# Reworked SBUF budget and issue order for the fused conv kernel: fixed raw buffers, precomputed filter weights and factored input, shorter softmax rows, manual ordering of the opening

A Trainium2 kernel in Tile, reviewed for correctness before it was run.

## The reference

~~~python
import numpy as np
import jax
import jax.numpy as jnp
def _softmax(x, axis=-1):
    return jax.nn.softmax(x, axis=axis)
def _gelu(x):
    return jax.nn.gelu(x, approximate=True)
def _silu(x):
    return jax.nn.silu(x)
def _sigmoid(x):
    return jax.nn.sigmoid(x)
def _layernorm(x, axis=-1, eps=1e-5):
    m = jnp.mean(x, axis=axis, keepdims=True)
    v = jnp.var(x, axis=axis, keepdims=True)
    return (x - m) / jnp.sqrt(v + eps)
def _scatter_add(tgt, idx, src, axis=0):
    return tgt.at[idx].add(src)
def _segment_sum(src, seg, n):
    return jax.ops.segment_sum(src, seg, n)
kernel_name = 'mk_conv_seq_d2_conv_nchw256_8c8d96'
def setup_inputs(seed: int = 0):
    np.random.seed(seed)
    _w = jnp.asarray
    def _rec_inputs():
        import jax
        import jax.numpy as jnp
        _gk = jax.random.key(seed)
        x = -0.0002928 + 1 * jax.random.normal(jax.random.fold_in(_gk, 1), (4, 256, 64, 64), jnp.float32)
        return x
    x = _rec_inputs()
    def _L0_conv_setup():
        import jax, jax.numpy as jnp
        import numpy as np
        from jax import lax
        B, C, H, W = (4, 256, 64, 64)
        DN = ('NCHW', 'OIHW', 'NCHW')
        key = jax.random.key(seed)
        k1, k2, k3, k4, k5 = jax.random.split(key, 5)
        x = jax.random.normal(k1, (B, C, H, W), dtype=jnp.float32)
        w1 = jax.random.normal(k2, (128, C, 7, 7), dtype=jnp.float32) * 0.02
        b1 = jax.random.normal(k3, (128,), dtype=jnp.float32) * 0.02
        w2 = jax.random.normal(k4, (49, 128, 1, 1), dtype=jnp.float32) * 0.02
        b2 = jax.random.normal(k5, (49,), dtype=jnp.float32) * 0.02
        return {'x': x, 'w1': w1, 'b1': b1, 'w2': w2, 'b2': b2}
    _L0_conv_all = _L0_conv_setup()
    _L0_conv_in = {k: v for k, v in _L0_conv_all.items() if k in ('w1', 'b1', 'w2', 'b2', )}
    del _L0_conv_all
    def _L1_conv_setup():
        import jax, jax.numpy as jnp
        import numpy as np
        EPS = 1e-05
        def _conv(x, w, stride=1, pad=0):
            return jax.lax.conv_general_dilated(x, w, window_strides=(stride, stride), padding=[(pad, pad), (pad, pad)], dimension_numbers=('NCHW', 'OIHW', 'NCHW'))
        def _bn_train(x, gamma, beta):
            mean = x.mean(axis=(0, 2, 3), keepdims=True)
            var = x.var(axis=(0, 2, 3), keepdims=True)
            xn = (x - mean) * jax.lax.rsqrt(var + EPS)
            return gamma[None, :, None, None] * xn + beta[None, :, None, None]
        key = jax.random.key(seed)
        ks = jax.random.split(key, 4)
        N, Cin, H, W = (32, 256, 56, 56)
        mid = 64
        return {'x': jax.random.normal(ks[0], (N, Cin, H, W), jnp.float32), 'w1': jax.random.normal(ks[1], (mid, Cin, 1, 1), jnp.float32), 'g1': jnp.ones((mid,), jnp.float32), 'b1': jnp.zeros((mid,), jnp.float32), 'w2': jax.random.normal(ks[2], (mid, mid, 3, 3), jnp.float32), 'g2': jnp.ones((mid,), jnp.float32), 'b2': jnp.zeros((mid,), jnp.float32), 'w3': jax.random.normal(ks[3], (4 * mid, mid, 1, 1), jnp.float32), 'g3': jnp.ones((4 * mid,), jnp.float32), 'b3': jnp.zeros((4 * mid,), jnp.float32)}
    _L1_conv_all = _L1_conv_setup()
    _L1_conv_in = {k: v for k, v in _L1_conv_all.items() if k in ('w1', 'g1', 'b1', 'w2', 'g2', 'b2', 'w3', 'g3', 'b3', )}
    del _L1_conv_all
    return {
        "x": x,
        "L0_conv_w1": _L0_conv_in["w1"],
        "L0_conv_b1": _L0_conv_in["b1"],
        "L0_conv_w2": _L0_conv_in["w2"],
        "L0_conv_b2": _L0_conv_in["b2"],
        "L1_conv_w1": _L1_conv_in["w1"],
        "L1_conv_g1": _L1_conv_in["g1"],
        "L1_conv_b1": _L1_conv_in["b1"],
        "L1_conv_w2": _L1_conv_in["w2"],
        "L1_conv_g2": _L1_conv_in["g2"],
        "L1_conv_b2": _L1_conv_in["b2"],
        "L1_conv_w3": _L1_conv_in["w3"],
        "L1_conv_g3": _L1_conv_in["g3"],
        "L1_conv_b3": _L1_conv_in["b3"],
    }
def reference(x, L0_conv_w1, L0_conv_b1, L0_conv_w2, L0_conv_b2, L1_conv_w1, L1_conv_g1, L1_conv_b1, L1_conv_w2, L1_conv_g2, L1_conv_b2, L1_conv_w3, L1_conv_g3, L1_conv_b3):
    import jax
    import jax.numpy as jnp
    def _L0_conv_ref(x, w1, b1, w2, b2):
        import jax, jax.numpy as jnp
        import numpy as np
        from jax import lax
        B, C, H, W = (4, 256, 64, 64)
        DN = ('NCHW', 'OIHW', 'NCHW')
        k = lax.conv_general_dilated(x, w1, window_strides=(1, 1), padding=[(6, 6), (6, 6)], rhs_dilation=(2, 2), dimension_numbers=DN) + b1[None, :, None, None]
        k = lax.conv_general_dilated(k, w2, window_strides=(1, 1), padding=[(0, 0), (0, 0)], dimension_numbers=DN) + b2[None, :, None, None]
        attn = jax.nn.softmax(k, axis=1)
        xp = jnp.pad(x, ((0, 0), (0, 0), (6, 6), (6, 6)))
        shifts = jnp.stack([xp[:, :, 2 * u:2 * u + x.shape[2], 2 * v:2 * v + x.shape[3]] for u in range(7) for v in range(7)], axis=1)
        return jnp.einsum('bkchw,bkhw->bchw', shifts, attn)
    def _L1_conv_ref(x, w1, g1, b1, w2, g2, b2, w3, g3, b3):
        import jax, jax.numpy as jnp
        import numpy as np
        EPS = 1e-05
        def _conv(x, w, stride=1, pad=0):
            return jax.lax.conv_general_dilated(x, w, window_strides=(stride, stride), padding=[(pad, pad), (pad, pad)], dimension_numbers=('NCHW', 'OIHW', 'NCHW'))
        def _bn_train(x, gamma, beta):
            mean = x.mean(axis=(0, 2, 3), keepdims=True)
            var = x.var(axis=(0, 2, 3), keepdims=True)
            xn = (x - mean) * jax.lax.rsqrt(var + EPS)
            return gamma[None, :, None, None] * xn + beta[None, :, None, None]
        residual = x
        h = jax.nn.relu(_bn_train(_conv(x, w1, 1, 0), g1, b1))
        h = jax.nn.relu(_bn_train(_conv(h, w2, 1, 1), g2, b2))
        h = _bn_train(_conv(h, w3, 1, 0), g3, b3)
        return jax.nn.relu(h + residual)
    def _gn(v, G=32, eps=1e-5):
        B_, C_, H_, W_ = v.shape
        g = v.reshape(B_, G, C_ // G, H_, W_)
        m = jnp.mean(g, axis=(2, 3, 4), keepdims=True)
        s = jnp.var(g, axis=(2, 3, 4), keepdims=True)
        return ((g - m) / jnp.sqrt(s + eps)).reshape(v.shape)
    def _ln_c(v, eps=1e-6):
        m = jnp.mean(v, axis=1, keepdims=True)
        s = jnp.var(v, axis=1, keepdims=True)
        return (v - m) / jnp.sqrt(s + eps)
    def _ln_t(v, eps=1e-5):
        m = jnp.mean(v, axis=-1, keepdims=True)
        s = jnp.var(v, axis=-1, keepdims=True)
        return (v - m) / jnp.sqrt(s + eps)
    def _to_tokens(v):
        B_, C_, H_, W_ = v.shape
        return v.reshape(B_, C_, H_ * W_).transpose(0, 2, 1)
    def _from_tokens(t, like):
        B_, C_, H_, W_ = like.shape
        return t.transpose(0, 2, 1).reshape(B_, C_, H_, W_)
    x = _L0_conv_ref(x, L0_conv_w1, L0_conv_b1, L0_conv_w2, L0_conv_b2)
    x = _L1_conv_ref(x, L1_conv_w1, L1_conv_g1, L1_conv_b1, L1_conv_w2, L1_conv_g2, L1_conv_b2, L1_conv_w3, L1_conv_g3, L1_conv_b3)
    return x
_drawn_inputs = setup_inputs
def setup_inputs(seed=0):
    import zlib
    import numpy as np
    out = dict(_drawn_inputs(seed))
    spreads = {'L1_conv_g1': (1.0, 0.2),
     'L1_conv_b1': (0.0, 0.1),
     'L1_conv_g2': (1.0, 0.2),
     'L1_conv_b2': (0.0, 0.1),
     'L1_conv_g3': (1.0, 0.2),
     'L1_conv_b3': (0.0, 0.1)}
    factors = {'L0_conv_b1': 8.0}
    for name, (base, spread) in spreads.items():
        noise = np.random.default_rng([zlib.crc32(name.encode()), seed]).standard_normal(out[name].shape)
        drawn = base * np.exp(spread * noise) if base else spread * noise
        out[name] = jnp.asarray(drawn.astype(out[name].dtype))
    for name, factor in factors.items():
        out[name] = (out[name] * factor).astype(out[name].dtype)
    return out
~~~

## The kernel before

This version passed the check below.

~~~python
from contextlib import ExitStack
import concourse.bass as bass
import concourse.tile as tile
from concourse import mybir
from concourse._compat import with_exitstack
F32 = mybir.dt.float32
AF = mybir.ActivationFunctionType
ALU = mybir.AluOpType
AX = mybir.AxisListType
PSUM = bass.MemoryType.PSUM
P = 128
B, C, H, W = 4, 256, 64, 64
NH = C // P
K7 = 7
K = K7 * K7
PAD = 6
NT = H // 8
MID = 64
EPS = 1e-5
Q = 4
R = W // 2
SKEW = 288
HP = H + 2 * PAD
WP = W + 2 * PAD
PAIRS = (0.4, 0.8, 1.25, 2.5)
NS, WS = 4, 8
KV = K7 * K
PH = (0, 40, 80, 116)
XL = 152
def _poly(squares):
    c = [1.0]
    for s in squares:
        c = [(c[i - 1] if i else 0.0) - s * (c[i] if i < len(c) else 0.0) for i in range(len(c) + 1)]
    return c
@with_exitstack
def conv_seq_kernel(ctx: ExitStack, tc: tile.TileContext, xp, xt, w1, b1, w2t, b2, m1t, g1, be1,
                    m2t, g2, be2, m3t, g3, be3, z, mask, pavg, out, ydram):
    nc = tc.nc
    skew = nc.dram_tensor("skew_dram", (P, 2, 64 * SKEW), F32, kind="Internal").ap()
    def pool(stack, name, bufs, space=None):
        kw = {} if space is None else {"space": space}
        return stack.enter_context(tc.tile_pool(name=name, bufs=bufs, **kw))
    keep = pool(ctx, "keep", 1)
    ident = keep.tile([P, P], F32, name="ident")
    w1m = keep.tile([P, NH, MID], F32, name="w1m")
    w3m = keep.tile([P, C], F32, name="w3m")
    pavg_sb = keep.tile([P, P], F32, name="pavg_sb")
    bn12 = keep.tile([P, 4], F32, name="bn12")
    bn3 = keep.tile([P, 2, NH], F32, name="bn3")
    st1 = keep.tile([P, 2 * NT, 6], F32, name="st1")
    xsort = nc.dram_tensor("xsort_dram", (P, R, B, XL), F32, kind="Internal").ap()
    aside = nc.dram_tensor("aside_dram", (1 + len(PAIRS), 2, NS, P, WS * K), F32, kind="Internal").ap()
    with ExitStack() as s0:
        cst = pool(s0, "cst", 1)
        slots = cst.tile([P, NS, WS, B, XL], F32, name="slots")
        xi = cst.tile([P, 2, R, P], F32, name="xi")
        w2sb = cst.tile([P, K], F32, name="w2sb")
        b1sb = cst.tile([P, 1], F32, name="b1sb")
        b1row = cst.tile([P, P], F32, name="b1row")
        b2sb = cst.tile([1, K], F32, name="b2sb")
        ones = cst.tile([1, P], F32, name="ones")
        bias = cst.tile([P, K], F32, name="bias")
        wc = cst.tile([P, NH, K7, KV], F32, name="wc")
        def stt(out, in0, scalar, in1):
            nc.vector.scalar_tensor_tensor(out, in0, scalar, in1, ALU.mult, ALU.add)
        def zero_rows(t):
            for n in (0, 1, 2, 35, 36, 37):
                o = PH[n % 4] + n // 4 * 4
                nc.gpsimd.memset(t[:, :, o : o + 4], 0.0)
        zero_rows(slots.rearrange("p s w b x -> p (s w b) x"))
        def sort_x(raw, b, i, dst):
            r = raw.rearrange("p (m a) w -> p a m w", a=2)
            for n in range(4):
                m0 = (n + 1) % 4
                t0 = (m0 + 3) // 4 + 4 * i
                o = PH[n] + 4 * t0
                for a in range(2):
                    nc.scalar.copy(
                        dst[:, :, o : o + 16].rearrange("p w (t a c) -> p a t w c", a=2, c=2)[:, a],
                        r[:, a, m0::4, PAD : PAD + W].rearrange("p t (w c) -> p t w c", c=2),
                    )
        squares = [p * p for p in PAIRS]
        d_zero = 1.0
        for s in squares:
            d_zero *= -s
        passes = [
            (PAIRS[0], None, squares),
            (PAIRS[1], squares[0], squares[1:]),
            (PAIRS[2], squares[1], squares[2:]),
            (PAIRS[3], None, squares[2:]),
            (None, None, squares[2:]),
        ]
        def combine(dst, row, first, coef):
            n = len(coef) - 1
            acc = row(first + 2 * n)
            for i in range(n - 1, -1, -1):
                stt(dst, row(first + 2 * i), coef[i], acc)
                acc = dst
        def transform(p, left, row, x0, x1):
            if p is None:
                combine(x0, row, 0, _poly(left))
                combine(x1, row, 1, _poly(left))
                return
            c = _poly([q for q in left if q != p * p])
            combine(x0, row, 2, c)
            combine(x1, row, 1, c)
            stt(x0, x1, p, x0)
            stt(x1, x1, -2.0 * p, x0)
        def rows_of(t, other=None):
            def row(n):
                k, o = n % 4, n // 4 * 4
                if other is not None and k >= 2:
                    o += (k - 2) * 36
                    return other[:, :, o : o + 32]
                return t[:, :, PH[k] + o : PH[k] + o + 32]
            return row
        def visit(s, p, factor, left, tp):
            t = slots[:, s].rearrange("p w b x -> p (w b) x")
            other = None
            if factor is not None:
                other = tp.tile([P, 32, 72], F32, tag="other", name="other")
                if left is squares_after_first:
                    n_even, n_odd = 36, 36
                else:
                    n_even, n_odd = 32, 36
                for k in range(2):
                    stt(
                        other[:, :, 36 * k : 36 * k + n_even],
                        t[:, :, PH[2 + k] : PH[2 + k] + n_even],
                        -factor,
                        t[:, :, PH[k] + 4 : PH[k] + 4 + n_even],
                    )
                for k in range(2):
                    v = t[:, :, PH[k] : PH[k] + 36]
                    stt(v, v, -factor, t[:, :, PH[2 + k] : PH[2 + k] + 36])
                for k in range(2):
                    nc.scalar.copy(
                        t[:, :, PH[2 + k] : PH[2 + k] + n_even], other[:, :, 36 * k : 36 * k + n_even]
                    )
            x = [xi[:, i, WS * s : WS * s + WS, :].rearrange("p w (b x) -> p (w b) x", b=B) for i in range(2)]
            transform(p, left, rows_of(t, other), x[0], x[1])
        squares_after_first = passes[1][2]
        def weights(p, half, up):
            if p is None:
                return wc[:, half, 0, :], wc[:, half, 6, :]
            ue = up.tile([P, KV], F32, tag="ue", name="ue")
            uo = up.tile([P, KV], F32, tag="uo", name="uo")
            stt(uo, wc[:, half, 5, :], p * p, wc[:, half, 3, :])
            stt(uo, uo, p * p, wc[:, half, 1, :])
            stt(ue, wc[:, half, 6, :], p * p, wc[:, half, 4, :])
            stt(ue, ue, p * p, wc[:, half, 2, :])
            stt(ue, ue, p * p, wc[:, half, 0, :])
            stt(ue, uo, p, ue)
            stt(uo, uo, -2.0 * p, ue)
            return ue, uo
        s1 = ExitStack()
        rawp = pool(s1, "rawp", 2)
        def load_raw(b, half, i):
            raw = rawp.tile([P, H // 2, WP], F32, tag="raw", name="raw")
            rr = slice(i * H // 2, (i + 1) * H // 2)
            nc.sync.dma_start(out=raw, in_=xp[b, half * P : (half + 1) * P, rr, :])
            return raw
        xall = [xi[:, i].rearrange("p w (b x) -> p w b x", b=B) for i in range(2)]
        with ExitStack() as s2:
            w1p = pool(s2, "w1p", 1)
            ps = pool(s2, "ps", 4, PSUM)
            w1raw = w1p.tile([P, C, K], F32, name="w1raw")
            nc.scalar.dma_start(out=w2sb, in_=w2t)
            nc.scalar.dma_start(out=b1sb, in_=b1[:, None])
            nc.scalar.dma_start(out=b2sb, in_=b2[None, :])
            nc.gpsimd.memset(ones, 1.0)
            for half in range(NH):
                for q in range(2 * half, 2 * half + 2):
                    nc.sync.dma_start(out=w1raw[:, 64 * q : 64 * q + 64, :], in_=w1[:, 64 * q : 64 * q + 64, :])
                for b in range(2 * half, 2 * half + 2):
                    dst = slots.rearrange("p s w b x -> p b (s w) x")[:, b]
                    for i in range(2):
                        sort_x(load_raw(b, 0, i), b, i, dst)
                    transform(passes[0][0], squares, rows_of(dst), xall[0][:, :, b], xall[1][:, :, b])
            nc.scalar.copy(b1row, b1sb.to_broadcast([P, P]))
            pb = ps.tile([P, 512], F32, tag="ps", name="pb")
            nc.tensor.matmul(pb[:, :K], b1row, w2sb, start=True, stop=False)
            nc.tensor.matmul(pb[:, :K], ones, b2sb, start=False, stop=True)
            nc.scalar.copy(bias, pb[:, :K])
            for half in range(NH):
                for u in range(K7):
                    pw = ps.tile([P, 512], F32, tag="ps", name="pw")
                    for v in range(K7):
                        nc.tensor.matmul(
                            pw[:, (6 - v) * K : (7 - v) * K],
                            w1raw[:, half * P : (half + 1) * P, u * K7 + v],
                            w2sb,
                            start=True,
                            stop=True,
                        )
                    nc.scalar.copy(wc[:, half, u, :], pw[:, :KV])
        nc.scalar.dma_start(out=ident, in_=z)
        nc.scalar.dma_start(out=w1m, in_=m1t)
        nc.scalar.dma_start(out=pavg_sb, in_=pavg)
        for g in range(2):
            half = slice(g * MID, (g + 1) * MID)
            nc.scalar.dma_start(out=w3m[half, :], in_=m3t)
            for i, a in enumerate((g1, be1, g2, be2)):
                nc.scalar.dma_start(out=bn12[half, i : i + 1], in_=a[:, None])
        nc.scalar.dma_start(out=bn3[:, 0, :], in_=g3.rearrange("(n p) -> p n", p=P))
        nc.scalar.dma_start(out=bn3[:, 1, :], in_=be3.rearrange("(n p) -> p n", p=P))
        accp = pool(s0, "accp", 1, PSUM)
        acc = [[accp.tile([P, 512], F32, name=f"acc{i}{s}") for s in range(NS)] for i in range(2)]
        def strip_taps(s, w):
            return max(0, WS * s - w + 3), min(K7, WS * s + WS - w + 3)
        def column_convs(s, u, first):
            for d in (s - 1, s, s + 1):
                if not 0 <= d < NS:
                    continue
                for i in range(2):
                    for w in range(WS * s, WS * s + WS):
                        lo, hi = strip_taps(d, w)
                        if lo >= hi:
                            continue
                        o = (w - 3 + lo - WS * d) * K
                        nc.tensor.matmul(
                            acc[i][d][:, o : o + (hi - lo) * K],
                            xi[:, i, w, :],
                            u[i][:, lo * K : hi * K],
                            start=(first and w == max(0, WS * d - 3)),
                            stop=(w == min(R - 1, WS * d + WS + 2)),
                            skip_group_check=True,
                        )
        with s1:
            up = pool(s1, "up", 2)
            tp = pool(s1, "tp", 1)
            svp = pool(s1, "svp", 4)
            stgp = pool(s1, "stgp", 1)
            stage = stgp.tile([P, R, XL], F32, name="stage")
            zero_rows(stage)
            for n, (p, factor, left) in enumerate(passes):
                u = weights(p, 0, up)
                for s in range(NS):
                    if n:
                        visit(s, p, factor, left, tp)
                    column_convs(s, u, True)
                    for d in ([s - 1] if s else []) + ([s] if s == NS - 1 else []):
                        for i in range(2):
                            sv = svp.tile([P, WS * K], F32, tag="sv", name="sv")
                            nc.scalar.copy(sv, acc[i][d][:, : WS * K])
                            nc.scalar.dma_start(out=aside[n, i, d], in_=sv)
                    if n == 0:
                        for i in range(2):
                            sort_x(load_raw(s, 1, i), s, i, stage)
                        nc.sync.dma_start(out=xsort[:, :, s, :], in_=stage)
        up = pool(s0, "up", 2)
        tp = pool(s0, "tp", 1)
        lp = pool(s0, "lp", 1)
        mp = pool(s0, "mp", 2)
        bkp = pool(s0, "bkp", 4)
        smp = pool(s0, "smp", 2)
        padp = pool(s0, "padp", 1)
        logit = lp.tile([P, NS, 4, WS * K], F32, name="logit")
        bias_s = bias.unsqueeze(1).to_broadcast([P, WS, K])
        padded = [padp.tile([P, 4, 4, SKEW], F32, name=f"padded{i}") for i in range(1)]
        for t in padded:
            nc.gpsimd.memset(t, 0.0)
        n_rows = [0]
        def finish(s):
            for h in range(2):
                e = logit[:, s].rearrange("p j (w k) -> p j w k", k=K)[:, :, 4 * h : 4 * h + 4, :]
                mx = smp.tile([P, 4, 4], F32, tag="mx", name="mx")
                sm = smp.tile([P, 4, 4], F32, tag="sm", name="sm")
                nc.vector.tensor_reduce(mx, e, AX.X, ALU.max)
                nc.vector.tensor_tensor(e, e, mx.unsqueeze(3).to_broadcast([P, 4, 4, K]), ALU.subtract)
                nc.scalar.activation(e, e, AF.Exp)
                nc.vector.tensor_reduce(sm, e, AX.X, ALU.add)
                nc.vector.reciprocal(sm, sm)
                row = padded[n_rows[0] % len(padded)]
                n_rows[0] += 1
                taps = row[:, :, :, : K7 * 32].rearrange("p j w (u x) -> p j w u x", x=32)[:, :, :, :, :K7]
                for j in range(4):
                    nc.vector.tensor_tensor(
                        taps[:, j],
                        e[:, j].rearrange("p w (u v) -> p w u v", v=K7),
                        sm[:, j].unsqueeze(2).unsqueeze(3).to_broadcast([P, 4, K7, K7]),
                        ALU.mult,
                    )
                for w in range(3):
                    if s == 0 and h == 0:
                        nc.gpsimd.memset(taps[:, :, w, :, : 3 - w], 0.0)
                    if s == NS - 1 and h == 1:
                        nc.gpsimd.memset(taps[:, :, 3 - w, :, 4 + w :], 0.0)
                w0 = WS * s + 4 * h
                nc.sync.dma_start(
                    out=skew.rearrange("n c (j w e) -> n (c j) w e", j=2, e=SKEW)[:, :, w0 : w0 + 4, :], in_=row
                )
        def outputs(n, p, s):
            if p is None:
                for i, j, f in ((0, 0, 1.0 / d_zero), (1, 3, 1.0)):
                    stt(logit[:, s, j, :], acc[i][s][:, : WS * K], f, logit[:, s, j, :])
                finish(s)
                return
            d = 2.0 * p * p
            for q in PAIRS:
                if q != p:
                    d *= p * p - q * q
            m = mp.tile([P, WS * K], F32, tag="m", name="m")
            t = mp.tile([P, WS * K], F32, tag="sum", name="sum")
            nc.scalar.copy(m, acc[0][s][:, : WS * K])
            nc.vector.tensor_tensor(t, acc[1][s][:, : WS * K], m, ALU.add)
            nc.vector.tensor_tensor(m, m, acc[1][s][:, : WS * K], ALU.subtract)
            for j in range(4):
                src, dst = (m if j % 2 else t), logit[:, s, j, :]
                if n == 0:
                    dst, src = (v.rearrange("p (w k) -> p w k", k=K) for v in (dst, src))
                    stt(dst, src, p**j / d, bias_s)
                else:
                    stt(dst, src, p**j / d, dst)
        for s in range(NS):
            nc.sync.dma_start(
                out=slots[:, s].rearrange("p w b x -> p w (b x)"),
                in_=xsort[:, WS * s : WS * s + WS].rearrange("p w b x -> p w (b x)"),
            )
        for n, (p, factor, left) in enumerate(passes):
            u = weights(p, 1, up)
            for s in range(NS):
                visit(s, p, factor, left, tp)
                for d in ([s] if s == 0 else []) + ([s + 1] if s + 1 < NS else []):
                    for i in range(2):
                        bk = bkp.tile([P, WS * K], F32, tag="bk", name="bk")
                        nc.sync.dma_start(out=bk, in_=aside[n, i, d])
                        nc.scalar.copy(acc[i][d][:, : WS * K], bk)
                column_convs(s, u, False)
                if s:
                    outputs(n, p, s - 1)
                if s == NS - 1:
                    outputs(n, p, s)
    keep2 = pool(ctx, "keep2", 1)
    w2blk = keep2.tile([P, 9, P], F32, name="w2blk")
    h1 = keep2.tile([P, 2, Q, R + 2, R + 2], F32, name="h1")
    nc.gpsimd.memset(w2blk, 0.0)
    for g in range(2):
        half = slice(g * MID, (g + 1) * MID)
        nc.scalar.dma_start(out=w2blk[half, :, half], in_=m2t)
    for s in range(2):
        nc.gpsimd.memset(h1[:, s, :, 0, :], 0.0)
        nc.gpsimd.memset(h1[:, s, :, R + 1, :], 0.0)
        nc.gpsimd.memset(h1[:, s, :, 1 : R + 1, 0], 0.0)
        nc.gpsimd.memset(h1[:, s, :, 1 : R + 1, R + 1], 0.0)
    with ExitStack() as s0:
        xtp = pool(s0, "xtp", 5)
        atp = pool(s0, "atp", 3)
        ap = pool(s0, "ap", 3)
        yp = pool(s0, "yp", 5)
        pa = pool(s0, "pa", 2, PSUM)
        py = pool(s0, "py", 3, PSUM)
        p1 = pool(s0, "p1", 3, PSUM)
        units = [(b + 2 * g, q) for b in range(2) for q in range(Q) for g in range(2)]
        ats, amats, xts, youts = {}, {}, {}, {}
        def load_xt(b, q, c):
            t = xtp.tile([P, NT + 1, C], F32, tag="xt", name="xt")
            src = xt[b].rearrange("j p q c -> (j p) q c")[:, q, :]
            r0 = 2 * c - 3
            nc.gpsimd.memset(t[:, 0, :], 0.0)
            nc.gpsimd.memset(t[:, NT, :], 0.0)
            nc.sync.dma_start(out=t[-r0 * R : P, 0, :], in_=src[: (4 + r0) * R])
            nc.sync.dma_start(
                out=t[:, 1:NT, :],
                in_=src[(4 + r0) * R : (4 * NT + r0) * R].rearrange("(a p) c -> p a c", p=P),
            )
            nc.sync.dma_start(out=t[: -r0 * R, NT, :], in_=src[(4 * NT + r0) * R :])
            xts[b, q, c] = t
        def load_at(b, q):
            t = atp.tile([P, NT, 256], F32, tag="at", name="at")
            src = skew.rearrange("(b t q) c x -> b q c t x", b=B, q=Q)[b, q]
            for c in range(2):
                nc.scalar.dma_start(
                    out=t[64 * c : 64 * c + 64],
                    in_=src[c, :, 3 : 3 + 64 * (SKEW - 1)].rearrange("t (p e) -> p t e", e=SKEW - 1)[:, :, :256],
                )
            ats[b, q] = t
        def turn(b, q):
            at = ats.pop((b, q))
            a = ap.tile([P, 2, 2 * NT, 64], F32, tag="a", name="a")
            for t in range(0, NT, 2):
                pt = pa.tile([P, 512], F32, tag="pa", name="pturn")
                for i in range(4):
                    nc.tensor.transpose(pt[:, i * P : (i + 1) * P], at[:, t + i // 2, i % 2 * P : (i % 2 + 1) * P], ident)
                dst = a[:, :, 2 * t : 2 * t + 4, :]
                src = pt.rearrange("p (i c x) -> p c i x", c=2, x=64)
                if t % 4:
                    nc.scalar.copy(dst, src)
                else:
                    nc.vector.tensor_copy(dst, src)
            amats[b, q] = a
        def gather(b, q):
            y = yp.tile([P, NH, R * R], F32, tag="y", name="y")
            am = amats.pop((b, q))
            for c in range(2):
                x = xts.pop((b, q, c))
                a = am[:, c].rearrange("p s x -> p (s x)")
                for half in range(NH):
                    pt = py.tile([P, 512], F32, tag="py", name="pgather")
                    for i in range(NT + 1):
                        lo, hi = max(0, 128 * i - 64), min(1024, 128 * i + 64)
                        o = 64 * max(0, i - 1)
                        nc.tensor.matmul(
                            pt[:, o : o + hi - lo],
                            x[:, i, half * P : (half + 1) * P],
                            a[:, lo:hi],
                            start=(i == 0),
                            stop=(i == NT),
                            skip_group_check=True,
                        )
                    dst = y[:, half].rearrange("p (t c x) -> p c t x", c=2, x=64)[:, c]
                    src = pt.rearrange("p (t x) -> p t x", x=64)
                    if half:
                        nc.scalar.copy(dst, src)
                    else:
                        nc.vector.tensor_copy(dst, src)
            nc.sync.dma_start(
                out=ydram[b, :, q * R * R : (q + 1) * R * R].rearrange("(n p) w -> p n w", p=P), in_=y
            )
            youts[b, q] = y
        def conv1(slot, q):
            ys = [youts.pop((slot + 2 * g, q)) for g in range(2)]
            for i in range(2):
                pt = p1.tile([P, 512], F32, tag="p1", name="pconv1")
                for n in range(NH):
                    for g in range(2):
                        nc.tensor.matmul(
                            pt[g * MID : (g + 1) * MID, :],
                            w1m[:, n, :],
                            ys[g][:, n, 512 * i : 512 * i + 512],
                            start=(n == 0),
                            stop=(n == NH - 1),
                            skip_group_check=True,
                        )
                nc.vector.bn_stats(st1[:, slot * NT + 2 * q + i, :], pt)
                nc.scalar.copy(
                    h1[:, slot, q, 1 + 16 * i : 17 + 16 * i, 1 : R + 1], pt.rearrange("p (r w) -> p r w", w=R)
                )
        for c in range(2):
            load_xt(*units[0], c)
            load_xt(*units[1], c)
        for n in range(2):
            load_at(*units[n])
        for n in range(len(units) + 2):
            if n < len(units):
                turn(*units[n])
            if n >= 3 and n % 2:
                conv1(*units[n - 3])
            if 1 <= n <= len(units):
                gather(*units[n - 1])
                if n + 1 < len(units):
                    load_xt(*units[n + 1], 0)
                    load_xt(*units[n + 1], 1)
                    load_at(*units[n + 1])
    w = pool(ctx, "w", 1)
    sm2 = pool(ctx, "sm2", 1)
    pb_ = pool(ctx, "pb", 6, PSUM)
    pst = pool(ctx, "pst", 1, PSUM)
    yin = pool(ctx, "yin", 20)
    op = pool(ctx, "op", 4)
    h2 = w.tile([P, 2, Q, R * R], F32, name="h2")
    st2 = w.tile([P, 2 * NT, 6], F32, name="st2")
    st3 = w.tile([P, NH, B * NT, 6], F32, name="st3")
    epst = w.tile([P, 1], F32, name="epst")
    nc.vector.memset(epst, EPS)
    def affine(mean, var, gamma, beta, n, name):
        sc = sm2.tile([P, n], F32, name=f"sc_{name}")
        sh = sm2.tile([P, n], F32, name=f"sh_{name}")
        nc.scalar.activation(sc, var, AF.Sqrt, bias=epst)
        nc.vector.reciprocal(sc, sc)
        nc.vector.tensor_tensor(sc, sc, gamma, ALU.mult)
        nc.vector.tensor_tensor(sh, mean, sc, ALU.mult)
        nc.vector.tensor_tensor(sh, beta, sh, ALU.subtract)
        return sc, sh
    def whole(st, gamma, beta, name):
        mv = sm2.tile([P, 2], F32, name=f"mv_{name}")
        nc.vector.bn_aggr(mv, st.rearrange("p n s -> p (n s)"))
        mean = sm2.tile([P, 1], F32, name=f"mean_{name}")
        var = sm2.tile([P, 1], F32, name=f"var_{name}")
        d = sm2.tile([P, 1], F32, name=f"d_{name}")
        pm = pst.tile([P, 1], F32, tag="pst", name="pm")
        nc.tensor.matmul(pm, pavg_sb, mv[:, 0:1], start=True, stop=True)
        nc.vector.tensor_copy(mean, pm)
        nc.vector.tensor_tensor(d, mv[:, 0:1], mean, ALU.subtract)
        nc.vector.tensor_tensor(d, d, d, ALU.mult)
        nc.vector.tensor_tensor(d, d, mv[:, 1:2], ALU.add)
        pv = pst.tile([P, 1], F32, tag="pst", name="pv")
        nc.tensor.matmul(pv, pavg_sb, d, start=True, stop=True)
        nc.vector.tensor_copy(var, pv)
        return affine(mean, var, gamma, beta, 1, name)
    ys = {}
    parts = [(slot + 2 * g, q, i) for slot in range(2) for i in range(2) for q in range(Q) for g in range(2)]
    def load_y(b, q, i):
        t = yin.tile([P, NH, 512], F32, tag="yin", name="yin_t")
        lo = q * R * R + 512 * i
        nc.sync.dma_start(out=t, in_=ydram[b, :, lo : lo + 512].rearrange("(n p) w -> p n w", p=P))
        ys[b, q, i] = t
    for part in parts[:20]:
        load_y(*part)
    sc1, sh1 = whole(st1, bn12[:, 0:1], bn12[:, 1:2], "1")
    def norm1(slot, i):
        lo, hi = ((1, 18), (18, R + 1))[i]
        for q in range(Q):
            v = h1[:, slot, q, lo:hi, 1 : R + 1]
            nc.scalar.activation(v, v, AF.Relu, bias=sh1, scale=sc1)
    for slot in range(2):
        norm1(slot, 0)
        for i in range(2):
            if i == 0:
                norm1(slot, 1)
            for q in range(Q):
                pt = pb_.tile([P, 512], F32, tag="pb", name="pconv2")
                for n in range(9):
                    dr, a = divmod(q // 2 + n // 3 - 1, 2)
                    dc, c = divmod(q % 2 + n % 3 - 1, 2)
                    r0, c0 = 1 + 16 * i + dr, 1 + dc
                    nc.tensor.matmul(
                        pt,
                        w2blk[:, n, :],
                        h1[:, slot, 2 * a + c, r0 : r0 + 16, c0 : c0 + R],
                        start=(n == 0),
                        stop=(n == 8),
                    )
                nc.vector.bn_stats(st2[:, slot * NT + Q * i + q, :], pt)
                nc.scalar.copy(h2[:, slot, q, 512 * i : 512 * (i + 1)], pt)
    sc2, sh2 = whole(st2, bn12[:, 2:3], bn12[:, 3:4], "2")
    def conv3(b, q, i, half):
        part, slot = slice(b // 2 * MID, (b // 2 + 1) * MID), b % 2
        pt = pb_.tile([P, 512], F32, tag="pb", name="pconv3")
        nc.tensor.matmul(
            pt, w3m[part, half * P : (half + 1) * P], h2[part, slot, q, 512 * i : 512 * (i + 1)], start=True, stop=True
        )
        return pt
    for slot in range(2):
        for i in range(2):
            for q in range(Q):
                v = h2[:, slot, q, 512 * i : 512 * (i + 1)]
                nc.scalar.activation(v, v, AF.Relu, bias=sh2, scale=sc2)
                for half in range(NH):
                    for b in (slot, 2 + slot):
                        nc.vector.bn_stats(st3[:, half, b * NT + Q * i + q, :], conv3(b, q, i, half))
    mv3 = sm2.tile([P, NH, 2], F32, name="mv3")
    for half in range(NH):
        nc.vector.bn_aggr(mv3[:, half, :], st3[:, half].rearrange("p n s -> p (n s)"))
    sc3, sh3 = affine(mv3[:, :, 0], mv3[:, :, 1], bn3[:, 0, :], bn3[:, 1, :], NH, "3")
    later = parts[20:]
    for slot in range(2):
        for i in range(2):
            for half in range(NH):
                o = {b: op.tile([P, H // 2, W], F32, tag="o", name="o") for b in (slot, 2 + slot)}
                for q in range(Q):
                    for b in (slot, 2 + slot):
                        v = ys[b, q, i][:, half, :]
                        nc.vector.scalar_tensor_tensor(
                            v, conv3(b, q, i, half), sc3[:, half : half + 1], v, ALU.mult, ALU.add
                        )
                        dst = o[b].rearrange("p (r a) (w c) -> p a c r w", a=2, c=2)[:, q // 2, q % 2]
                        nc.scalar.activation(
                            dst, v.rearrange("p (r w) -> p r w", w=R), AF.Relu, bias=sh3[:, half : half + 1]
                        )
                for b in (slot, 2 + slot):
                    nc.scalar.dma_start(
                        out=out[b, half * P : (half + 1) * P, 2048 * i : 2048 * (i + 1)],
                        in_=o[b].rearrange("p r w -> p (r w)"),
                    )
            for part in later[:8]:
                load_y(*part)
            later = later[8:]
def _constants():
    import numpy as np
    ident = np.eye(P, dtype=np.float32)
    mask = np.zeros((1, 1), np.float32)
    i = np.arange(P) % MID
    pavg = np.where(i[:, None] == i[None, :], 0.5, 0.0).astype(np.float32)
    return ident, mask, pavg
def kernel(**inputs):
    import numpy as np
    import concourse.bacc as _bacc
    import concourse.tile as _tile
    from concourse.bass_utils import run_bass_kernel_spmd as _run
    a = {k: np.asarray(v) for k, v in inputs.items()}
    x = a["x"]
    z, mask, pavg = _constants()
    feeds = {
        "xp": np.pad(x, ((0, 0), (0, 0), (0, 0), (PAD, PAD))),
        "xt": x.reshape(B, C, NT, 4, 2, 32, 2).transpose(0, 2, 3, 5, 4, 6, 1).reshape(B, NT, P, 4, C),
        "w1": a["L0_conv_w1"].reshape(P, C, K),
        "b1": a["L0_conv_b1"],
        "w2t": a["L0_conv_w2"].reshape(K, P).T,
        "b2": a["L0_conv_b2"],
        "m1t": a["L1_conv_w1"].reshape(MID, NH, P).transpose(2, 1, 0),
        "g1": a["L1_conv_g1"],
        "be1": a["L1_conv_b1"],
        "m2t": a["L1_conv_w2"].reshape(MID, MID, 9).transpose(1, 2, 0),
        "g2": a["L1_conv_g2"],
        "be2": a["L1_conv_b2"],
        "m3t": a["L1_conv_w3"].reshape(C, MID).T,
        "g3": a["L1_conv_g3"],
        "be3": a["L1_conv_b3"],
        "z": z,
        "mask": mask,
        "pavg": pavg,
    }
    nc = _bacc.Bacc("TRN2", target_bir_lowering=False, num_devices=1)
    arrays, args = {}, []
    for name, v in feeds.items():
        v = np.ascontiguousarray(v)
        arrays[f"in_{name}_dram"] = v
        args.append(nc.dram_tensor(f"in_{name}_dram", v.shape, mybir.dt.from_np(v.dtype), kind="ExternalInput").ap())
    args.append(nc.dram_tensor("out_0_dram", (B, C, H * W), F32, kind="ExternalOutput").ap())
    args.append(nc.dram_tensor("y_dram", (B, C, H * W), F32, kind="Internal").ap())
    with _tile.TileContext(nc) as tc:
        conv_seq_kernel(tc, *args)
    r = _run(nc, [arrays], core_ids=[0])
    return r.results[0]["out_0_dram"].reshape(B, C, H, W)
~~~

## The change

The change shortens the opening of the kernel by issuing weight products, input sorting and the first transform in a chosen order under `tc.manual_schedule`. It moves work off the second channel half: that half's weights are computed before it starts, and the input with the first factor applied is kept in `fsort`. Softmax rows shrink from `SKEW` to `TAPS` elements, with the zero tails written to DRAM once, and rotate over three buffers, two of them in dead parts of `slots`. The raw input buffers become permanent so that they can prefetch the first `xt` unit, which is paid for with one fewer `yin` buffer.

~~~diff
--- before.py
+++ after.py
@@ -19,13 +19,15 @@
 EPS = 1e-5
 Q = 4
 R = W // 2
 SKEW = 288
+TAPS = 32 * K7
 HP = H + 2 * PAD
 WP = W + 2 * PAD
 PAIRS = (0.4, 0.8, 1.25, 2.5)
 NS, WS = 4, 8
 KV = K7 * K
+NY = 19
 PH = (0, 40, 80, 116)
 XL = 152
 def _poly(squares):
     c = [1.0]
@@ -47,9 +49,24 @@
     pavg_sb = keep.tile([P, P], F32, name="pavg_sb")
     bn12 = keep.tile([P, 4], F32, name="bn12")
     bn3 = keep.tile([P, 2, NH], F32, name="bn3")
     st1 = keep.tile([P, 2 * NT, 6], F32, name="st1")
+    raws = [keep.tile([P, H // 2, WP], F32, name=f"raw{i}") for i in range(2)]
+    first_xt = {}
+    def load_xt(t, b, q, c):
+        src = xt[b].rearrange("j p q c -> (j p) q c")[:, q, :]
+        r0 = 2 * c - 3
+        nc.gpsimd.memset(t[:, 0, :], 0.0)
+        nc.gpsimd.memset(t[:, NT, :], 0.0)
+        nc.sync.dma_start(out=t[-r0 * R : P, 0, :], in_=src[: (4 + r0) * R])
+        nc.sync.dma_start(
+            out=t[:, 1:NT, :],
+            in_=src[(4 + r0) * R : (4 * NT + r0) * R].rearrange("(a p) c -> p a c", p=P),
+        )
+        nc.sync.dma_start(out=t[: -r0 * R, NT, :], in_=src[(4 * NT + r0) * R :])
+        return t
     xsort = nc.dram_tensor("xsort_dram", (P, R, B, XL), F32, kind="Internal").ap()
+    fsort = nc.dram_tensor("fsort_dram", (P, R, B, XL), F32, kind="Internal").ap()
     aside = nc.dram_tensor("aside_dram", (1 + len(PAIRS), 2, NS, P, WS * K), F32, kind="Internal").ap()
     with ExitStack() as s0:
         cst = pool(s0, "cst", 1)
         slots = cst.tile([P, NS, WS, B, XL], F32, name="slots")
@@ -113,51 +130,48 @@
                     o += (k - 2) * 36
                     return other[:, :, o : o + 32]
                 return t[:, :, PH[k] + o : PH[k] + o + 32]
             return row
+        def apply_factor(t, factor, n, tp):
+            other = tp.tile([P, 32, 72], F32, tag="other", name="other")
+            for k in range(2):
+                stt(
+                    other[:, :, 36 * k : 36 * k + n],
+                    t[:, :, PH[2 + k] : PH[2 + k] + n],
+                    -factor,
+                    t[:, :, PH[k] + 4 : PH[k] + 4 + n],
+                )
+            for k in range(2):
+                v = t[:, :, PH[k] : PH[k] + 36]
+                stt(v, v, -factor, t[:, :, PH[2 + k] : PH[2 + k] + 36])
+            for k in range(2):
+                nc.scalar.copy(t[:, :, PH[2 + k] : PH[2 + k] + n], other[:, :, 36 * k : 36 * k + n])
+            return other
         def visit(s, p, factor, left, tp):
             t = slots[:, s].rearrange("p w b x -> p (w b) x")
             other = None
             if factor is not None:
-                other = tp.tile([P, 32, 72], F32, tag="other", name="other")
-                if left is squares_after_first:
-                    n_even, n_odd = 36, 36
-                else:
-                    n_even, n_odd = 32, 36
-                for k in range(2):
-                    stt(
-                        other[:, :, 36 * k : 36 * k + n_even],
-                        t[:, :, PH[2 + k] : PH[2 + k] + n_even],
-                        -factor,
-                        t[:, :, PH[k] + 4 : PH[k] + 4 + n_even],
-                    )
-                for k in range(2):
-                    v = t[:, :, PH[k] : PH[k] + 36]
-                    stt(v, v, -factor, t[:, :, PH[2 + k] : PH[2 + k] + 36])
-                for k in range(2):
-                    nc.scalar.copy(
-                        t[:, :, PH[2 + k] : PH[2 + k] + n_even], other[:, :, 36 * k : 36 * k + n_even]
-                    )
+                other = apply_factor(t, factor, 36 if factor == squares[0] else 32, tp)
             x = [xi[:, i, WS * s : WS * s + WS, :].rearrange("p w (b x) -> p (w b) x", b=B) for i in range(2)]
             transform(p, left, rows_of(t, other), x[0], x[1])
-        squares_after_first = passes[1][2]
-        def weights(p, half, up):
+        def weights(p, half, u):
             if p is None:
                 return wc[:, half, 0, :], wc[:, half, 6, :]
-            ue = up.tile([P, KV], F32, tag="ue", name="ue")
-            uo = up.tile([P, KV], F32, tag="uo", name="uo")
+            ue, uo = u[:, 0, :], u[:, 1, :]
             stt(uo, wc[:, half, 5, :], p * p, wc[:, half, 3, :])
             stt(uo, uo, p * p, wc[:, half, 1, :])
             stt(ue, wc[:, half, 6, :], p * p, wc[:, half, 4, :])
             stt(ue, ue, p * p, wc[:, half, 2, :])
             stt(ue, ue, p * p, wc[:, half, 0, :])
             stt(ue, uo, p, ue)
             stt(uo, uo, -2.0 * p, ue)
             return ue, uo
+        u_tiles = [cst.tile([P, 2, KV], F32, name="u0")]
         s1 = ExitStack()
-        rawp = pool(s1, "rawp", 2)
+        n_raw = [0]
         def load_raw(b, half, i):
-            raw = rawp.tile([P, H // 2, WP], F32, tag="raw", name="raw")
+            raw = raws[n_raw[0] % 2]
+            n_raw[0] += 1
             rr = slice(i * H // 2, (i + 1) * H // 2)
             nc.sync.dma_start(out=raw, in_=xp[b, half * P : (half + 1) * P, rr, :])
             return raw
         xall = [xi[:, i].rearrange("p w (b x) -> p w b x", b=B) for i in range(2)]
@@ -168,33 +182,48 @@
             nc.scalar.dma_start(out=w2sb, in_=w2t)
             nc.scalar.dma_start(out=b1sb, in_=b1[:, None])
             nc.scalar.dma_start(out=b2sb, in_=b2[None, :])
             nc.gpsimd.memset(ones, 1.0)
-            for half in range(NH):
-                for q in range(2 * half, 2 * half + 2):
-                    nc.sync.dma_start(out=w1raw[:, 64 * q : 64 * q + 64, :], in_=w1[:, 64 * q : 64 * q + 64, :])
-                for b in range(2 * half, 2 * half + 2):
-                    dst = slots.rearrange("p s w b x -> p b (s w) x")[:, b]
-                    for i in range(2):
-                        sort_x(load_raw(b, 0, i), b, i, dst)
-                    transform(passes[0][0], squares, rows_of(dst), xall[0][:, :, b], xall[1][:, :, b])
             nc.scalar.copy(b1row, b1sb.to_broadcast([P, P]))
             pb = ps.tile([P, 512], F32, tag="ps", name="pb")
             nc.tensor.matmul(pb[:, :K], b1row, w2sb, start=True, stop=False)
             nc.tensor.matmul(pb[:, :K], ones, b2sb, start=False, stop=True)
             nc.scalar.copy(bias, pb[:, :K])
-            for half in range(NH):
-                for u in range(K7):
-                    pw = ps.tile([P, 512], F32, tag="ps", name="pw")
-                    for v in range(K7):
-                        nc.tensor.matmul(
-                            pw[:, (6 - v) * K : (7 - v) * K],
-                            w1raw[:, half * P : (half + 1) * P, u * K7 + v],
-                            w2sb,
-                            start=True,
-                            stop=True,
-                        )
-                    nc.scalar.copy(wc[:, half, u, :], pw[:, :KV])
+            def product(half, u, copy):
+                pw = ps.tile([P, 512], F32, tag="ps", name="pw")
+                for v in range(K7):
+                    nc.tensor.matmul(
+                        pw[:, (6 - v) * K : (7 - v) * K],
+                        w1raw[:, half * P : (half + 1) * P, u * K7 + v],
+                        w2sb,
+                        start=True,
+                        stop=True,
+                    )
+                copy(wc[:, half, u, :], pw[:, :KV])
+            def load_w1(half):
+                for q in range(2 * half, 2 * half + 2):
+                    nc.sync.dma_start(out=w1raw[:, 64 * q : 64 * q + 64, :], in_=w1[:, 64 * q : 64 * q + 64, :])
+            def first(b, us):
+                dst = slots.rearrange("p s w b x -> p b (s w) x")[:, b]
+                for i in range(2):
+                    sort_x(load_raw(b, 0, i), b, i, dst)
+                    for u in us[i::2]:
+                        product(1, u, nc.scalar.copy)
+                for s in range(NS) if b == B - 1 else [slice(None)]:
+                    w = slice(WS * s, WS * s + WS) if b == B - 1 else s
+                    transform(passes[0][0], squares, rows_of(dst[:, w]), xall[0][:, w, b], xall[1][:, w, b])
+            with tc.manual_schedule(engines={mybir.EngineType.DVE, mybir.EngineType.Activation, mybir.EngineType.SP}):
+                load_w1(0)
+                for u in range(5):
+                    product(0, u, nc.vector.tensor_copy)
+                first(0, ())
+                load_w1(1)
+                for u in range(5, K7):
+                    product(0, u, nc.vector.tensor_copy)
+                u_first = weights(passes[0][0], 0, u_tiles[0])
+                first(1, (0, 1))
+                first(2, (2, 3))
+                first(3, (4, 5, 6))
         nc.scalar.dma_start(out=ident, in_=z)
         nc.scalar.dma_start(out=w1m, in_=m1t)
         nc.scalar.dma_start(out=pavg_sb, in_=pavg)
         for g in range(2):
@@ -225,17 +254,23 @@
                             start=(first and w == max(0, WS * d - 3)),
                             stop=(w == min(R - 1, WS * d + WS + 2)),
                             skip_group_check=True,
                         )
+        u_tiles.append(pool(s0, "u1p", 1).tile([P, 2, KV], F32, name="u1"))
         with s1:
-            up = pool(s1, "up", 2)
             tp = pool(s1, "tp", 1)
             svp = pool(s1, "svp", 4)
             stgp = pool(s1, "stgp", 1)
             stage = stgp.tile([P, R, XL], F32, name="stage")
             zero_rows(stage)
+            ends = stgp.tile([P, 8, SKEW - TAPS], F32, name="ends")
+            nc.gpsimd.memset(ends, 0.0)
+            for i in range(16):
+                nc.sync.dma_start(
+                    out=skew.rearrange("n c (x e) -> n (c x) e", e=SKEW)[:, 8 * i : 8 * i + 8, TAPS:], in_=ends
+                )
             for n, (p, factor, left) in enumerate(passes):
-                u = weights(p, 0, up)
+                u = weights(p, 0, u_tiles[n % 2]) if n else u_first
                 for s in range(NS):
                     if n:
                         visit(s, p, factor, left, tp)
                     column_convs(s, u, True)
@@ -247,20 +282,26 @@
                     if n == 0:
                         for i in range(2):
                             sort_x(load_raw(s, 1, i), s, i, stage)
                         nc.sync.dma_start(out=xsort[:, :, s, :], in_=stage)
-        up = pool(s0, "up", 2)
-        tp = pool(s0, "tp", 1)
+                    if n == len(PAIRS) - 1:
+                        nc.sync.dma_start(out=stage, in_=xsort[:, :, s, :])
+                        apply_factor(stage, squares[0], 36, tp)
+                        nc.sync.dma_start(out=fsort[:, :, s, :], in_=stage)
+            later = [wc[:, 0, 1:3, :], wc[:, 0, 3:5, :], u_tiles[0], u_tiles[1]]
+            u_later = [weights(p, 1, u) for p, u in zip(PAIRS, later)] + [weights(None, 1, None)]
+        for c in range(2):
+            t = raws[c].rearrange("p r w -> p (r w)")[:, : (NT + 1) * C].rearrange("p (a c) -> p a c", c=C)
+            first_xt[0, 0, c] = load_xt(t, 0, 0, c)
         lp = pool(s0, "lp", 1)
-        mp = pool(s0, "mp", 2)
         bkp = pool(s0, "bkp", 4)
         smp = pool(s0, "smp", 2)
-        padp = pool(s0, "padp", 1)
+        s3 = ExitStack()
+        tp = pool(s3, "tp", 1)
+        mp = pool(s3, "mp", 2)
         logit = lp.tile([P, NS, 4, WS * K], F32, name="logit")
         bias_s = bias.unsqueeze(1).to_broadcast([P, WS, K])
-        padded = [padp.tile([P, 4, 4, SKEW], F32, name=f"padded{i}") for i in range(1)]
-        for t in padded:
-            nc.gpsimd.memset(t, 0.0)
+        padded = []
         n_rows = [0]
         def finish(s):
             for h in range(2):
                 e = logit[:, s].rearrange("p j (w k) -> p j w k", k=K)[:, :, 4 * h : 4 * h + 4, :]
@@ -272,9 +313,9 @@
                 nc.vector.tensor_reduce(sm, e, AX.X, ALU.add)
                 nc.vector.reciprocal(sm, sm)
                 row = padded[n_rows[0] % len(padded)]
                 n_rows[0] += 1
-                taps = row[:, :, :, : K7 * 32].rearrange("p j w (u x) -> p j w u x", x=32)[:, :, :, :, :K7]
+                taps = row.rearrange("p j w (u x) -> p j w u x", x=32)[:, :, :, :, :K7]
                 for j in range(4):
                     nc.vector.tensor_tensor(
                         taps[:, j],
                         e[:, j].rearrange("p w (u v) -> p w u v", v=K7),
@@ -287,9 +328,9 @@
                     if s == NS - 1 and h == 1:
                         nc.gpsimd.memset(taps[:, :, 3 - w, :, 4 + w :], 0.0)
                 w0 = WS * s + 4 * h
                 nc.sync.dma_start(
-                    out=skew.rearrange("n c (j w e) -> n (c j) w e", j=2, e=SKEW)[:, :, w0 : w0 + 4, :], in_=row
+                    out=skew.rearrange("n c (j w e) -> n (c j) w e", j=2, e=SKEW)[:, :, w0 : w0 + 4, :TAPS], in_=row
                 )
         def outputs(n, p, s):
             if p is None:
                 for i, j, f in ((0, 0, 1.0 / d_zero), (1, 3, 1.0)):
@@ -311,17 +352,30 @@
                     dst, src = (v.rearrange("p (w k) -> p w k", k=K) for v in (dst, src))
                     stt(dst, src, p**j / d, bias_s)
                 else:
                     stt(dst, src, p**j / d, dst)
-        for s in range(NS):
+        def load_slot(s, src):
             nc.sync.dma_start(
                 out=slots[:, s].rearrange("p w b x -> p w (b x)"),
-                in_=xsort[:, WS * s : WS * s + WS].rearrange("p w b x -> p w (b x)"),
+                in_=src[:, WS * s : WS * s + WS].rearrange("p w b x -> p w (b x)"),
             )
+        for s in range(NS):
+            load_slot(s, xsort)
         for n, (p, factor, left) in enumerate(passes):
-            u = weights(p, 1, up)
+            u = u_later[n]
+            if p is None:
+                s3.close()
+                padded.append(pool(s0, "padp", 1).tile([P, 4, 4, TAPS], F32, name="padded"))
+                for s in range(2):
+                    t = slots[:, s].rearrange("p w b x -> p (w b x)")[:, : 16 * TAPS]
+                    padded.append(t.rearrange("p (j w e) -> p j w e", j=4, w=4))
+                nc.gpsimd.memset(padded[0], 0.0)
             for s in range(NS):
-                visit(s, p, factor, left, tp)
+                visit(s, p, None if n == 1 else factor, left, tp)
+                if n == 0:
+                    load_slot(s, fsort)
+                if p is None and s < 2:
+                    nc.gpsimd.memset(padded[1 + s], 0.0)
                 for d in ([s] if s == 0 else []) + ([s + 1] if s + 1 < NS else []):
                     for i in range(2):
                         bk = bkp.tile([P, WS * K], F32, tag="bk", name="bk")
                         nc.sync.dma_start(out=bk, in_=aside[n, i, d])
@@ -352,21 +406,8 @@
         py = pool(s0, "py", 3, PSUM)
         p1 = pool(s0, "p1", 3, PSUM)
         units = [(b + 2 * g, q) for b in range(2) for q in range(Q) for g in range(2)]
         ats, amats, xts, youts = {}, {}, {}, {}
-        def load_xt(b, q, c):
-            t = xtp.tile([P, NT + 1, C], F32, tag="xt", name="xt")
-            src = xt[b].rearrange("j p q c -> (j p) q c")[:, q, :]
-            r0 = 2 * c - 3
-            nc.gpsimd.memset(t[:, 0, :], 0.0)
-            nc.gpsimd.memset(t[:, NT, :], 0.0)
-            nc.sync.dma_start(out=t[-r0 * R : P, 0, :], in_=src[: (4 + r0) * R])
-            nc.sync.dma_start(
-                out=t[:, 1:NT, :],
-                in_=src[(4 + r0) * R : (4 * NT + r0) * R].rearrange("(a p) c -> p a c", p=P),
-            )
-            nc.sync.dma_start(out=t[: -r0 * R, NT, :], in_=src[(4 * NT + r0) * R :])
-            xts[b, q, c] = t
         def load_at(b, q):
             t = atp.tile([P, NT, 256], F32, tag="at", name="at")
             src = skew.rearrange("(b t q) c x -> b q c t x", b=B, q=Q)[b, q]
             for c in range(2):
@@ -435,11 +476,18 @@
                 nc.vector.bn_stats(st1[:, slot * NT + 2 * q + i, :], pt)
                 nc.scalar.copy(
                     h1[:, slot, q, 1 + 16 * i : 17 + 16 * i, 1 : R + 1], pt.rearrange("p (r w) -> p r w", w=R)
                 )
-        for c in range(2):
-            load_xt(*units[0], c)
-            load_xt(*units[1], c)
+        def more_xt(n):
+            for c in range(2):
+                key = (*units[n], c)
+                if key in first_xt:
+                    xts[key] = first_xt[key]
+                else:
+                    t = xtp.tile([P, NT + 1, C], F32, tag="xt", name="xt")
+                    xts[key] = load_xt(t, *key)
+        for n in range(2):
+            more_xt(n)
         for n in range(2):
             load_at(*units[n])
         for n in range(len(units) + 2):
             if n < len(units):
@@ -448,16 +496,15 @@
                 conv1(*units[n - 3])
             if 1 <= n <= len(units):
                 gather(*units[n - 1])
                 if n + 1 < len(units):
-                    load_xt(*units[n + 1], 0)
-                    load_xt(*units[n + 1], 1)
+                    more_xt(n + 1)
                     load_at(*units[n + 1])
     w = pool(ctx, "w", 1)
     sm2 = pool(ctx, "sm2", 1)
     pb_ = pool(ctx, "pb", 6, PSUM)
     pst = pool(ctx, "pst", 1, PSUM)
-    yin = pool(ctx, "yin", 20)
+    yin = pool(ctx, "yin", NY)
     op = pool(ctx, "op", 4)
     h2 = w.tile([P, 2, Q, R * R], F32, name="h2")
     st2 = w.tile([P, 2 * NT, 6], F32, name="st2")
     st3 = w.tile([P, NH, B * NT, 6], F32, name="st3")
@@ -494,9 +541,9 @@
         t = yin.tile([P, NH, 512], F32, tag="yin", name="yin_t")
         lo = q * R * R + 512 * i
         nc.sync.dma_start(out=t, in_=ydram[b, :, lo : lo + 512].rearrange("(n p) w -> p n w", p=P))
         ys[b, q, i] = t
-    for part in parts[:20]:
+    for part in parts[:NY]:
         load_y(*part)
     sc1, sh1 = whole(st1, bn12[:, 0:1], bn12[:, 1:2], "1")
     def norm1(slot, i):
         lo, hi = ((1, 18), (18, R + 1))[i]
@@ -542,9 +589,9 @@
     mv3 = sm2.tile([P, NH, 2], F32, name="mv3")
     for half in range(NH):
         nc.vector.bn_aggr(mv3[:, half, :], st3[:, half].rearrange("p n s -> p (n s)"))
     sc3, sh3 = affine(mv3[:, :, 0], mv3[:, :, 1], bn3[:, 0, :], bn3[:, 1, :], NH, "3")
-    later = parts[20:]
+    later = parts[NY:]
     for slot in range(2):
         for i in range(2):
             for half in range(NH):
                 o = {b: op.tile([P, H // 2, W], F32, tag="o", name="o") for b in (slot, 2 + slot)}
~~~

## The check

The check is the build for the chip, then a run in the instruction-level simulator with its race detector on. The run must end, and the outputs must be finite and agree with the reference within bounds. The ways it can end:

A. it passes
B. a data race: two accesses to the same memory (SBUF, PSUM or DRAM) that nothing orders, a PSUM bank conflict among them
C. a semaphore race: a wait that different increments can meet, or an increment or clear that is not ordered with a wait and can change what the wait sees
D. deadlock or hang: instructions wait on each other for ever, whether the build finds the cycle, the simulator stops, or the run times out
E. NaN or inf turns up in an output or on the way
F. wrong values: finite, but they differ from the reference by more than the check allows
G. a read of memory that was never written or still holds another tile's data, or an access out of bounds
H. the build refuses the kernel: no space, an operand or instruction that the hardware rules do not allow, or a check of the builder such as low-precision accumulation
I. the chip stops the program with an error

## The review, before the run

**SBUF space.** This is the tightest budget, in bytes per partition with 32-byte padding. `keep` is now 22464, because the two `raws` add 19456. `cst` is 134304.
- Opening: plus `w1raw` 50176 gives 206944.
- First half: plus `u1`, `tp`, `svp`, `stage` and `ends` gives 196512.
- Second half: plus `u1`, `lp`, `bkp`, `smp`, `tp` and `mp` gives 206624. After `s3.close()`, `padp` (14336) replaces 15488.
- Gather phase: 200256.
- Last phase: 64064 + 34720 + 480 + 19·4096 + 32768 = 209856.

The Trainium skill's SBUF page gives about 208 KiB usable, which is 212992. All phases fit, and 20 `yin` buffers would not. Pools close in stack order: `s3` is on top of `smp` when it closes.

**`yin` with 19 slots.** Parts 0–18 are loaded first. After (0,0) frees 0–7, parts 19–26 load. After (0,1) frees 8–15, parts 27–31 load. (1,0) uses 16–23 and (1,1) uses 24–31, so every part is present and no load waits on a later consumer.

**Filter weights.** `later` overwrites `wc[:, 0, 1:5]` only after every half-0 `weights` call. Pass 4 of half 0 reads `wc[:, 0, 0]` and `wc[:, 0, 6]`, which stay intact. `u_tiles[0]` and `u_tiles[1]` were last read in passes 2 and 3. The four half-1 pairs occupy distinct storage.

**`fsort`.** In pass 3 `stage` is filled whole from `xsort`, factored with n=36 and written back, one batch per `s`. `tp` is free there because pass 3 has no factor. In the second half `load_slot(s, fsort)` follows `visit(s)` of pass 0, and pass 1 passes `None` as its factor. Row 6 is then read at 84..116, which `apply_factor` copied back. Pass 2 needs `t[PH[2+k] : +36]`, also valid. The arithmetic matches the old path.

**Softmax rows.** `padded[1+s]` aliases `slots[:, s]`: 3584 of 4864 elements, cleared after the last `visit(s)`. `finish(0)` runs at s=1, after both clears. Each use rewrites all seven taps, and the edge memsets follow the tap writes. `ends` covers 16·8 = 128 rows at 224..288 and the row DMAs cover 0..224. Every element that `load_at` reads is therefore written, and the two sets are disjoint.

**`raws`.** 2432 elements hold the 2304 of an `xt` tile. Two memsets and three DMAs fill the whole view. The keys (0,0,c) equal `units[0]`. Reuse after `sort_x` is a tracked dependency on a persistent tile.

**Opening order.** `first(1..3)` issues half-1 products 0,1; 2,3; 4,6,5. All seven half-0 products precede `u_first`. `w1raw` halves load before their products. Listed engines keep program order, and program order respects the data and the four `ps` slots, so no cycle appears. The split transform for b=3 uses matching `[P, 8, 32]` views.

**PSUM.** Accumulation flags are unchanged. Half-0 products are now evacuated by VectorE instead of ScalarE, each from its own bank.

**DRAM ordering.** `xsort`, `aside` and `skew` already relied on tracked DRAM dependencies. `fsort` uses the same mechanism.

**Least trust.** The row store `[:, :, w0 : w0 + 4, :TAPS]` no longer merges w with e. Matched element by element it is 128 × 4 × 4 × 224, where every other DMA here needs at most three dimensions. A three-dimension limit in the builder would refuse it. Against that, n and (c j) merge in DRAM (4·9216 = 36864), leaving three dimensions there, and the SBUF side is two. The chip's DMA notes describe source and destination shapes that may differ. `tc.manual_schedule` is the second unknown, since only its use is visible here.

Chances: A 0.71, B 0.04, C 0.01, D 0.05, E 0.01, F 0.03, G 0.02, H 0.12, I 0.01.

Forecast: A

## The result

The version passed the check. It also gave the right result on a Trainium2 chip.

## Why

The check passed and the chip gave the right result. No variant with a part removed was run, so each slip below is reasoned from the code and not run.

**Softmax rows in `slots`.** `padded[1]` and `padded[2]` are views of `slots[:, 0]` and `slots[:, 1]`. The clear, `nc.gpsimd.memset(padded[1 + s], 0.0)`, comes after the last `visit(s, ...)` in code order, so it is ordered behind that visit's reads. `finish(0)` is reached through `outputs(n, p, s - 1)` at s=1, after both clears. Clearing both views before the s loop would have wiped the input of that last transform. Leaving the clear out would have put old input values in columns 7 to 31 of each 32-wide group, because `finish` writes only the seven taps.

**Tails of `skew`.** Row stores now cover `:TAPS`, which is 0 to 224 of each 288. `load_at` reads 256 elements per run from offset 3 with pitch 287. Run 0 reaches offset 258 of row 0, and runs 4 to 63 start in the previous row's tail, because run p starts at 288p + 3 - p. The sixteen `ends` stores write 224 to 288 of all 16·8 = 128 rows per partition. Without them the reads would meet unwritten DRAM.

**Factored input.** In pass 3 of the first half, `apply_factor(stage, squares[0], 36, tp)` does for each batch what `visit` used to do in pass 1. `load_slot(s, fsort)` follows `visit(s)` of pass 0, and pass 1 receives `None if n == 1 else factor`. Row 6 of pass 1 reads offsets 84 to 116, the end of the 36 values copied back from 80. With n=32 the last four would have been stale. Keeping the factor in pass 1 would have applied it twice.

**Filter weights.** `later` places two half-1 pairs in `wc[:, 0, 1:5]` and two in `u_tiles`. By then every half-0 `weights` call has been issued. Pass 4 of the first half still multiplies by `wc[:, 0, 0, :]` and `wc[:, 0, 6, :]`, which are not overwritten. A range such as `0:2` would have had to wait for those matmuls where the code now stands, and would have changed their operand if issued before them.

**Opening order.** SP issues `load_w1(0)`, two raw loads, then `load_w1(1)`. ScalarE's first half-1 product copy comes after that in code order, inside `first(1, (0, 1))`. VectorE evacuates half-0 products 5 and 6 after the transform of batch 0, which needs earlier ScalarE sorts and the earlier `zero_rows` memsets. The four `ps` slots are therefore freed by instructions that wait on nothing later. Moving a half-1 product ahead of `load_w1(1)` would have read unwritten `w1raw`.

**Space.** The last phase needs 209856 bytes per partition with 19 `yin` tiles. Twenty would need 213952, above the roughly 208 KiB (212992 bytes) that the Trainium skill's "SBUF — State Buffer" page gives as usable. The reload schedule still fits: 19 tiles, then 8, then 5 make up all 32 parts.

**Row store.** Cutting rows to `:TAPS` stops w and e from merging, but n and (c j) merge in DRAM because 4·9216 = 36864. The build accepted it.

The evidence does not settle how `tc.manual_schedule` orders the listed engines, or which DMA shapes the builder would refuse. It also says nothing about speed.

## On a chip

The second half's sums must start from the ScalarE-written `acc` seeds on silicon too: those matmuls run without a start flag and rely on written-bits left by the first half. By the Trainium skill's "PSUM — Partial Sum Buffer" page such a matmul adds only where the bit is set. The code sets those bits on every used column in the first half, and the chip run gave the right result.

## The review in hindsight

The forecast was right. What decided it was following each reused buffer to its last reader, as in "cleared after the last `visit(s)`. `finish(0)` runs at s=1, after both clears", together with a per-phase byte count that showed 19 `yin` tiles fit and 20 do not.

One step whose conclusion held but whose argument was thin is "Listed engines keep program order, and program order respects the data and the four `ps` slots, so no cycle appears". The meaning of `tc.manual_schedule` was assumed, and TensorE is not among the listed engines. The review admitted this later as its second unknown, but the slot chain from half-0 evacuations to half-1 products could have been written out. It shows that each evacuation waits only on earlier work.

The place named as least trusted, the row store, was harmless. The review already had the argument that n and (c j) merge to three dimensions, so this doubt rested on a builder limit that nothing printed above states.

## What to carry to other kernels

When a dead buffer becomes scratch, find the last reader in code order and check that the clear follows it and precedes the first use. When a store is shortened, list every element the later reader touches and find who now writes the rest. When a step is moved into an earlier pass, check that it is skipped at its old place and that the stored extent covers every later read. Recount bytes per partition for each phase when a tile becomes permanent.
